# A change to a kernel

A Trainium2 kernel in raw Bass. Each change is traced through the code before it is run; then its result is given, and at the end why.

## The inputs

From the reference program:

~~~python
kernel_name = 'mk_decoder_preln_d2_seqx_r8_1ef056'
~~~

The reference program's inputs, by name, type and shape:

~~~text
x: float32 [4, 256, 128]
ctx_1024: float32 [4, 256, 128]
mask_BxS2_bk0: bool [4, 256]
L0_attn_in_proj_w: float32 [128, 772]
L0_attn_conv_w: float32 [512, 1, 4]
L0_attn_conv_b: float32 [512]
L0_attn_dt_bias: float32 [4]
L0_attn_A_log: float32 [4]
L0_attn_D: float32 [4]
L0_attn_norm_w: float32 [256]
L0_attn_out_proj_w: float32 [256, 128]
L0_xattn_ln_x_w: float32 [128]
L0_xattn_ln_x_b: float32 [128]
L0_xattn_ln_l_w: float32 [128]
L0_xattn_ln_l_b: float32 [128]
L0_xattn_Wq: float32 [128, 512]
L0_xattn_Wkv: float32 [128, 1024]
L0_xattn_q_scale: float32 [64]
L0_xattn_k_scale: float32 [64]
L0_xattn_Wo: float32 [512, 128]
L0_xattn_ln_o_w: float32 [128]
L0_xattn_ln_o_b: float32 [128]
L0_ffn_wf: float32 [128, 128]
L0_ffn_uf: float32 [128, 128]
L0_ffn_bf: float32 [128]
L0_ffn_wi: float32 [128, 128]
L0_ffn_ui: float32 [128, 128]
L0_ffn_bi: float32 [128]
L0_ffn_wc: float32 [128, 128]
L0_ffn_uc: float32 [128, 128]
L0_ffn_bc: float32 [128]
L0_ffn_wo: float32 [128, 128]
L0_ffn_uo: float32 [128, 128]
L0_ffn_bo: float32 [128]
L0_ffn_in_c: float32 [128]
L1_attn_qw: float16 [128, 128]
L1_attn_kw: float16 [128, 128]
L1_attn_vw: float16 [128, 128]
L1_attn_ow: float16 [128, 128]
L1_xattn_wq: float32 [128, 128]
L1_xattn_wk: float32 [128, 128]
L1_xattn_wv: float32 [128, 128]
L1_xattn_wo: float32 [128, 128]
L1_ffn_gate_w: float32 [16, 128]
L1_ffn_ws_in: float32 [128, 128]
L1_ffn_vs_in: float32 [128, 128]
L1_ffn_ws_out: float32 [128, 128]
L1_ffn_e_win: float32 [16, 128, 64]
L1_ffn_e_vin: float32 [16, 128, 64]
L1_ffn_e_wout: float32 [16, 64, 128]
~~~

## The kernel

This version passes the check below. Parts that the changes do not touch are left out, as marked.

~~~python
from contextlib import ExitStack
import concourse.bass as bass
from concourse import mybir
F32 = mybir.dt.float32
F16 = mybir.dt.float16
BF16 = mybir.dt.bfloat16
U8 = mybir.dt.uint8
U32 = mybir.dt.uint32
I32 = mybir.dt.int32
ALU = mybir.AluOpType
ACT = mybir.ActivationFunctionType
AX = mybir.AxisListType
P = 128
B = 4
S = 256
D = 128
NT = B * S // P
# ... lines 18 to 21 left out
XH = 8
XD = 64
XC = 4
AH = 16
AD = 8
TOPC = 5
E = 16
TOPE = 4
HC = 9
PADE = E + 4
SPEC_M = [("in_w", 772), ("conv_w", 16), ("conv_b", 4), ("dt_bias", 4), ("a_log", 4), ("skip", 2), ("norm_w", 2), ("out_w", 256)]
SPEC_X = [("lnx_w", 1), ("lnx_b", 1), ("lnl_w", 1), ("lnl_b", 1), ("q_scale", 1), ("k_scale", 1), ("wq", 512), ("wkv", 1024), ("wo", 512),
          ("lno_w", 128), ("lno_b", 128), ("q_scale_row", 64), ("k_scale_row", 64)]
SPEC_F = [("wf", 128), ("uf", 128), ("wi", 128), ("ui", 128), ("wc", 128), ("uc", 128), ("wo", 128), ("uo", 128),
          ("bf", 1), ("bi", 1), ("bc", 1), ("bo", 1), ("in_c", 1)]
SPEC_A = [("qw", 128), ("kw", 128), ("vw", 128), ("ow", 128)]
SPEC_C = [("wq", 128), ("wk", 128), ("wv", 128), ("wo", 128)]
SPEC_E = [("gate", 16), ("ws_in", 128), ("vs_in", 128), ("e_win", 1024), ("e_vin", 1024), ("w_out", 1152)]
SPEC_K = [("ident", 128), ("ones", 128), ("tri", 128), ("gmask", 384), ("dft", 768), ("idft", 512), ("keep", 1), ("sixteen", 1),
          ("jmod", 8), ("bd", 128), ("permute", 128)]
SPEC_R = [("cos", 256), ("sin", 256)]
SPEC_H = [("ident", 128), ("selq1", 512), ("selq2", 512), ("selk1", 512), ("selk2", 512)]
SPEC_B = [("ident", 128), ("mask_row", 128), ("mask_col", 128), ("expand", 1024)]
# ... lines 45 to 47 left out
    at, out = 0, {}
# ... lines 49 to 55 left out
        self.number = {}
    def add(self, key):
        assert key not in self.number, key
        self.number[key] = len(self.number)
        return self.number[key]
def decoder(nc, io, stages=6):
    ctx = ExitStack()
    with ctx:
# ... lines 64 to 68 left out
        for_act, for_vec = Uses(0), Uses(4)
        def pbank(uses, key, n=512):
            b = uses.first + uses.number[key] % 4
            return ps[:, b * 512:b * 512 + n]
        w_m, w_x, w_f = sb("w_m", [P, width(SPEC_M)]), sb("w_x", [P, width(SPEC_X)]), sb("w_f", [P, width(SPEC_F)])
        w_k = sb("w_k", [P, width(SPEC_K)])
        M, X0, F, K = columns(w_m, SPEC_M), columns(w_x, SPEC_X), columns(w_f, SPEC_F), columns(w_k, SPEC_K)
        ident = K["ident"]
# ... lines 77 to 79 left out
        uT = [sb(f"uT{i}", [P, B, S]) for i in range(2)]
# ... lines 81 to 88 left out
        XTOP = 13664
        WA = 24128
        WB = 12800
        regA, regB = sb("regA", [P, WA]), sb("regB", [P, WB])
        class Carve:
            def __init__(self, region, size, at=0):
                self.region, self.size, self.at = region, size, at
            def f32(self, n):
                a = self.region[:, self.at:self.at + n]
                self.at += n
                assert self.at <= self.size, (self.at, self.size)
                return a
            def f16(self, n):
                return self.f32(n // 2).bitcast(F16)
            def bf16(self, n):
                return self.f32(n // 2).bitcast(BF16)
# ... lines 105 to 149 left out
        A1, C1, R, KH, KB = columns(w_a, SPEC_A), columns(w_c, SPEC_C), columns(w_r, SPEC_R), columns(w_h, SPEC_H), columns(w_b, SPEC_B)
        above = a.at
# ... lines 152 to 167 left out
        mneg = a.f16(2 * 2 * 4 * 128).rearrange("p (v q j c) -> p v q j c", v=2, q=2, j=4)
        oc1 = a.f32(2 * 256).rearrange("p (v n) -> p v n", v=2)
        or1 = a.f32(2 * 256).rearrange("p (v q n) -> p v q n", v=2, q=2)
        rec1 = a.f32(B * 32).rearrange("p (b q h) -> p b q h", b=B, q=2)
# ... lines 172 to 178 stand in the diff
        top = a.f32(B * 8).rearrange("p (b n) -> p b n", b=B)
        topi = a.f32(B * 8).rearrange("p (b n) -> p b n", b=B).bitcast(U32)
        topf = a.f32(B * 8).rearrange("p (b n) -> p b n", b=B)
        tope = a.f32(B * 8).rearrange("p (b n) -> p b n", b=B)
        ntop = a.f32(B)
        tsum = a.f32(B)
        trec = a.f32(B)
        delta = a.f32(B * 8).rearrange("p (b n) -> p b n", b=B)
        deli = a.f32(B * 8).rearrange("p (b n) -> p b n", b=B).bitcast(U32)
        delm = a.f32(B * 8).rearrange("p (b n) -> p b n", b=B).bitcast(U32)
        delf = a.f32(B * 8).rearrange("p (b n) -> p b n", b=B)
        hit = a.f32(B * 5 * 8).rearrange("p (b k j) -> p b k j", b=B, k=5)
        hitw = a.f32(B * 5 * 8).rearrange("p (b k j) -> p b k j", b=B, k=5)
        roll = a.f32(B * 8).rearrange("p (b j) -> p b j", b=B)
        mbd = a.f32(B * 128).rearrange("p (b h j) -> p b h j", b=B, h=16)
        place = a.f32(B * 512).rearrange("p (b t h r) -> p b t h r", b=B, t=2, h=2)
        a = Carve(regA, XTOP)
        hid = a.f32(HC * 1024).rearrange("p (c t) -> p c t", c=HC)
        sil = a.f32(2 * 512).rearrange("p (v n) -> p v n", v=2)
        hmul = a.f32(2 * 512).rearrange("p (v n) -> p v n", v=2)
        gex = a.f32(NT * E).rearrange("p (t e) -> p t e", t=NT)
        gde = a.f32(NT * E).rearrange("p (t e) -> p t e", t=NT)
        gpad = a.f32(NT * PADE).rearrange("p (t e) -> p t e", t=NT)
        grep = a.f32(NT * PADE).rearrange("p (t e) -> p t e", t=NT)
        gtop = a.f32(NT * 8).rearrange("p (t e) -> p t e", t=NT)
        gfind = a.f32(NT * 8).rearrange("p (t e) -> p t e", t=NT)
        gsum = a.f32(NT)
        grec = a.f32(NT)
        comb = a.f32(NT * E).rearrange("p (t e) -> p t e", t=NT)
        comr = a.f32(2 * NT * E).rearrange("p (v t e) -> p v t e", v=2, t=NT)
        comb3 = a.bf16(NT * 48).rearrange("p (t s e) -> p t s e", t=NT, s=3)
        combT = a.bf16(1024)
        bb = Carve(regB, WB)
        w_e = bb.f32(width(SPEC_E))
        G = columns(w_e, SPEC_E)
        va1 = bb.f32(NT * AH * 32).rearrange("p (t h n) -> p t h n", t=NT, h=AH)
        kr = bb.f32(2 * 512).rearrange("p (h b n) -> p h b n", h=2, b=B)
        vr = bb.f32(2 * 512).rearrange("p (h b n) -> p h b n", h=2, b=B)
        vo = bb.f32(1024).rearrange("p (b n) -> p b n", b=B)
        pr = bb.f32(3 * 512).rearrange("p (f n) -> p f n", f=3)
        names = ["x_in", "m_in", "k_in", "c_in", "xw_in", "f_in", "a_in", "h_in", "r_in", "b_in", "c1_in", "e_in", "mask_in", "stored"]
        x_in, m_in, k_in, c_in, xw_in, f_in, a_in, h_in, r_in, b_in, c1_in, e_in, mask_in, stored = [sem(n) for n in names]
        act_full, act_free, vec_full, vec_free = sem("act_full"), sem("act_free"), sem("vec_full"), sem("vec_free")
# ... lines 222 to 270 left out
        for step, s, tile in ORDER:
# ... lines 272 to 274 left out
        for n in range(4 * B + 4):
            b, i = n // 4, n % 4
            if b + 1 < B:
                AORDER.append(("row", b + 1, i))
# ... lines 279 to 283 left out
                AORDER.append(("back", (n - 2) // 4, (n - 2) % 4))
            if b + 1 < B and i == 3:
                AORDER.append(("stack", b + 1, 0))
            if n >= 4 and i == 2:
# ... lines 288 to 295 stand in the diff
        den_ready, decay_ready, msq_ready, rms_ready = sem("den_ready"), sem("decay_ready"), sem("msq_ready"), sem("rms_ready")
        sq_ready, ssq_ready, rnk_ready = sem("sq_ready"), sem("ssq_ready"), sem("rnk_ready")
        val_ones, vac_mask, shift_ready = sem("val_ones"), sem("vac_mask"), sem("shift_ready")
# ... lines 299 to 301 left out
        place_zero, prod_ready, mbd_ready, corr_diff, corr_exp = sem("place_zero"), sem("prod_ready"), sem("mbd_ready"), sem("corr_diff"), sem("corr_exp")
        gpad_set, comb_ready = sem("gpad_set"), sem("comb_ready")
        res_ready, rest_ready = sem("res_ready"), sem("rest_ready")
        @block.tensor
        def _(pe):
            def act_bank(key):
                n = for_act.add(key)
                if n >= 4:
                    pe.wait_ge(act_free, n - 3)
                return pbank(for_act, key)
            def vec_bank(key):
                n = for_vec.add(key)
                if n >= 4:
                    pe.wait_ge(vec_free, n - 3)
                return pbank(for_vec, key)
            def act_has(key):
                pe.wait_ge(act_free, for_act.number[key] + 1)
            def vec_has(key):
                pe.wait_ge(vec_free, for_vec.number[key] + 1)
            def rows_turn(k, b):
                pe.wait_ge(ln_rows, 4 * k + b + 1)
                t = act_bank(("uT", k, b))
                for hf in range(2):
                    last = pe.transpose(t[:, hf * P:(hf + 1) * P], urow[ROW[k]][:, 2 * b + hf, :], ident)
                last.then_inc(act_full, 1)
            def values(s, tile):
                if s == 0:
                    act_has(("uT", 1, tile // 2))
                else:
                    vec_has(("uT", 2, tile // 2))
# ... lines 332 to 334 left out
            def head_rows(s, tile):
                u = UNIT[s, tile]
                if s == 0:
                    act_has(("uT", 1, tile // 2))
                else:
                    vec_has(("uT", 2, tile // 2))
                t = vec_bank(("kr", u))
                w = X0["wq"] if s == 2 else X0["wkv"][:, 0:512]
                pe.matmul(t, (uT[0] if s else cnT)[:, tile // 2, tile % 2 * P:(tile % 2 + 1) * P], w, start=True, stop=True).then_inc(vec_full, 1)
            def head_turn(s, tile):
# ... lines 345 to 349 left out
                last.then_inc(act_full, 1)
                if s == 2:
                    t = act_bank(("qT", u)).bitcast(F16)
                    for c in range(XC):
                        last = pe.transpose(t[:, c * P:(c + 1) * P], parts[:, u % 2, 1024 + c * P:1024 + (c + 1) * P], ident16)
                    last.then_inc(act_full, 1)
            def corr_rows(name, b):
                t = act_bank(("cr", name, b))
                for hf in range(2):
# ... lines 359 to 370 stand in the diff
            pe.wait_ge(m_in, 16)
            act_has(("uT", 0, B - 1))
            t = vec_bank("dt")
            for tile in range(NT):
                last = pe.matmul(t[:, tile * MH:(tile + 1) * MH], uT[0][:, tile // 2, tile % 2 * P:(tile % 2 + 1) * P],
                                 M["in_w"][:, 768:772], start=True, stop=True)
            last.then_inc(vec_full, 1)
            for kind, b, c in ORDER:
                h = c
                if kind == "in":
                    t = vec_bank(("in", b, c)) if c >= 2 else act_bank(("in", b, c))
                    pe.matmul(t, M["in_w"][:, c * P:(c + 1) * P], uT[0][:, 2 * b:2 * b + 2, :], start=True, stop=True)\
                      .then_inc(vec_full if c >= 2 else act_full, 1)
                elif kind == "cum":
# ... lines 385 to 388 left out
                    pe.matmul(t[:, :, 1, :], K["ones"], da[:, 0::2, :], start=False, stop=True).then_inc(vec_full, 1)
# ... lines 390 to 406 left out
                elif kind == "front":
                    pe.wait_ge(conv_ready, 4 * (b // 2) + 2)
                    t = vec_bank(("xrow", b))
                    for hf in range(2):
                        for c in range(2):
                            at = b * S + hf * P
# ... lines 413 to 452 left out
                elif kind == "sim":
# ... lines 454 to 457 left out
                    at = b % 2 * S
# ... lines 459 to 464 left out
                elif kind == "pv":
# ... lines 466 to 472 left out
                    at = h % 2 * 64
# ... lines 474 to 477 left out
                    last.then_inc(vec_full, 1)
                elif kind == "result":
# ... lines 480 to 485 left out
                    last.then_inc(vec_full, 1)
                elif kind == "corr_rows":
                    if b == "k" and h == 0:
                        pe.wait_ge(c1_in, 16)
                    corr_rows(b, h)
                elif kind == "corr_vo":
                    act_has(("cr", "v", B - 1))
                    for bp in range(2):
                        t = act_bank(("vo", bp))
                        for i in range(2):
                            for hf in range(2):
                                at = (2 * i + hf) * P
                                last = pe.matmul(t[:, at:at + P], vr[:, hf, 2 * bp + i, :], C1["wo"], start=True, stop=True)
# ... lines 499 to 505 stand in the diff
                    for hf in range(2):
                        last = pe.transpose(t[:, hf * P:(hf + 1) * P], urow[ROW[3]][:, 2 * b + hf, :], ident)
                    last.then_inc(vec_full, 1)
                elif kind == "gates":
                    if b == 0:
                        pe.wait_ge(f_in, 16)
                    vec_has(("uT", 3, b))
                    fi, g = act_bank(("fi", b)), act_bank(("g", b))
# ... lines 514 to 519 left out
                    last.then_inc(act_full, 2)
# ... lines 521 to 563 left out
            for kind, b, i in AORDER:
# ... lines 565 to 612 left out
                elif kind == "pv":
# ... lines 614 to 621 left out
                    last.then_inc(act_full, 1)
                elif kind == "back":
# ... lines 624 to 627 left out
                    last.then_inc(vec_full, 1)
                elif kind == "turn":
                    vec_has(("aback", b, 3))
                    t = act_bank(("oT1", b))
                    for qt in range(2):
                        last = pe.transpose(t[:, qt * P:(qt + 1) * P], or1[:, b % 2, qt, :], ident)
                    last.then_inc(act_full, 1)
                else:
                    act_has(("oT1", b))
                    t = vec_bank(("out4", b))
                    for qt in range(2):
                        last = pe.matmul(t[:, qt * P:(qt + 1) * P], oT1[:, b % 2, qt * P:(qt + 1) * P], wa32[:, 384:512], start=True, stop=True)
# ... lines 640 to 691 stand in the diff
                    pe.matmul(t, w1, uT[0][:, 2 * p:2 * p + 2, :], start=True, stop=True).then_inc(act_full, 1)
# ... lines 693 to 711 stand in the diff
            steps = 0
            def after(ins):
                nonlocal steps
                steps += 1
                ins.then_inc(act_step, 1)
                act.wait_ge(act_step, steps)
            def full(key):
                act.wait_ge(act_full, for_act.number[key] + 1)
            def vec_bank_full(key):
                act.wait_ge(vec_full, for_vec.number[key] + 1)
            def vec_bank_read(key):
                act.wait_ge(vec_free, for_vec.number[key] + 1)
            def copy_out(key, dst, src, scale=1.0):
                full(key)
                act.activation(dst, src, ACT.Copy, scale=scale).then_inc(act_free, 1)
            def copy_uT(k, b):
                copy_out(("uT", k, b), uT[ROW[k]][:, b, :], pbank(for_act, ("uT", k, b), S))
            def values(s, tile):
# ... lines 730 to 732 left out
                act.activation(dst, pbank(for_act, key).rearrange("p (c s d) -> p c s d", c=XC, s=2), ACT.Copy,
                               scale=maskf[:, tile:tile + 1] if s == 0 else 1.0).then_inc(act_free, 1)
# ... lines 735 to 740 left out
            def head_lead(s, tile):
# ... lines 742 to 748 left out
                if s == 2:
                    rows = sqr[:, u % 2, :].rearrange("p (h d) -> p h d", h=XH).unsqueeze(2).broadcast_to([P, XH, 2, XD])
                    dst = parts[:, u % 2, 0:1024].rearrange("p (h s d) -> p h s d", h=XH, s=2)
                else:
                    rows = sqr[:, u % 2, :].rearrange("p (c s d) -> p c s d", c=XC, s=2)
                    dst = parts[:, u % 2, 0:1024].rearrange("p (c s d) -> p c s d", c=XC, s=4)[:, :, 0::3, :]
                act.activation(dst, rows, ACT.Copy).then_inc(lead_parts, 1)
            def head_turned(s, tile):
                u = UNIT[s, tile]
                at = (tile % 4 if s else tile) * P
# ... lines 759 to 761 left out
            def corr_rows(name, b):
                copy_out(("cr", name, b), {"q": qr, "k": kr, "v": vr}[name][:, :, b, :],
                         pbank(for_act, ("cr", name, b), 256).rearrange("p (h n) -> p h n", h=2))
# ... lines 765 to 858 left out
            for p in range(2):
# ... lines 860 to 863 left out
                for k in range(2):
                    act.wait_ge(rope_ready, 2 * p + k + 1)
                    act.activation(qh[:, k, 0, p * 512:(p + 1) * 512], rot[:, k, 0, :], ACT.Copy).then_inc(lead_ready, 1)
# ... lines 867 to 869 left out
            for kind, b, i in AORDER:
# ... lines 871 to 875 left out
                elif kind == "col":
                    for part in range(3):
                        key = ("col", b, i, part)
                        full(key)
                        act.activation(pT1[:, n % 3, part * 512:(part + 1) * 512], pbank(for_act, key), ACT.Exp, scale=1.0 / 11.3125)\
                           .then_inc(act_free, 1)
                elif kind == "pv":
                    if n >= 2:
                        vec_bank_full(("aback", (n - 2) // 4, (n - 2) % 4))
                    copy_out(("apv", b, i), oc1[:, n % 2, :], pbank(for_act, ("apv", b, i), 256))
                elif kind == "turn":
                    if b >= 2:
                        vec_bank_full(("out4", b - 2))
# ... lines 889 to 915 stand in the diff
                        vec_bank_read(used[-2])
                    act.activation(sil[:, len(used) % 2, :], pbank(for_act, key), ACT.Silu).then_inc(act_free, 1)
                    used.append(("cw" if c < 8 else "vin", p, c))
        @block.vector
        def _(vec):
            steps = 0
            def after(ins):
                nonlocal steps
                steps += 1
                ins.then_inc(vec_step, 1)
                vec.wait_ge(vec_step, steps)
            def full(key):
                vec.wait_ge(vec_full, for_vec.number[key] + 1)
            def own(key):
                vec.wait_ge(vec_free, for_vec.number[key] + 1)
            def act_read(key):
                vec.wait_ge(act_free, for_act.number[key] + 1)
            def var(k, b, src):
                vec.bn_stats(stats[:, k, 2 * b, :], src[:, 2 * b, :])
                after(vec.bn_stats(stats[:, k, 2 * b + 1, :], src[:, 2 * b + 1, :]))
                vec.bn_aggr(mv[:, k, 2 * b, :], stats[:, k, 2 * b, :])
                vec.bn_aggr(mv[:, k, 2 * b + 1, :], stats[:, k, 2 * b + 1, :]).then_inc(ln_var, 1)
            def rows(k, b, src):
                vec.wait_ge(ln_rstd, 4 * k + b + 1)
                for t in (2 * b, 2 * b + 1):
                    last = vec.tensor_scalar(urow[ROW[k]][:, t, :], src[:, t, :], mv[:, k, t, 0:1], rstd[:, k, t:t + 1],
                                             ALU.subtract, ALU.mult)
                last.then_inc(ln_rows, 1)
            def residual(key, b):
                full(key)
                xb = x[:, 2 * b:2 * b + 2, :]
                vec.tensor_tensor(xb, xb, pbank(for_vec, key, 256).rearrange("p (t n) -> p t n", t=2), ALU.add).then_inc(vec_free, 1)
                own(key)
# ... lines 949 to 980 left out
                vec.tensor_tensor(row, pbank(for_vec, ("kr", u)).rearrange("p (h d) -> p h d", h=XH),
                                  rnk[:, s, tile, :].unsqueeze(2).broadcast_to([P, XH, XD]), ALU.mult).then_inc(vec_free, 1)
# ... lines 983 to 1037 left out
                    vec.tensor_tensor(gm, pbank(for_vec, ("G", b), 384), K["gmask"], ALU.mult).then_inc(vec_free, 1)
# ... lines 1039 to 1163 left out
            for kind, b, i in AORDER:
                n = 4 * b + i
                if kind == "row":
                    for part in range(3):
# ... lines 1168 to 1170 left out
                        vec.tensor_reduce(dst, pbank(for_vec, key).rearrange("p (j k) -> p j k", j=heads), AX.X, ALU.max).then_inc(vec_free, 1)
                    if i == 3:
                        own(key)
                        if b >= 2:
                            vec.wait_ge(act_full, for_act.number[("st2", b - 2, 1)] + 1)
# ... lines 1176 to 1179 left out
                elif kind == "back":
                    key = ("aback", b, i)
                    full(key)
                    t = pbank(for_vec, key, 256).rearrange("p (q j n) -> p q j n", q=2, j=4)
                    d = rec1[:, b, :, 4 * i:4 * i + 4].unsqueeze(3)
                    after(vec.reciprocal(d, t[:, :, :, AD:AD + 1]))
                    o = or1[:, b % 2, :, :].rearrange("p q (j i d) -> p q j i d", j=4, i=4)[:, :, :, i, :]
                    vec.tensor_tensor(o, t[:, :, :, 0:AD], d.broadcast_to([P, 2, 4, AD]), ALU.mult).then_inc(vec_free, 1)
                elif kind == "out":
                    residual(("out4", b), b)
                    var(5, b, x)
# ... lines 1191 to 1265 stand in the diff
                    act_read(("hin", p, c))
                    if c == 8:
                        vec.tensor_tensor(o, sil[:, n % 2, :], pbank(for_vec, ("vin", p, c)), ALU.mult).then_inc(vec_free, 1)
                    else:
                        vec.tensor_tensor(hmul[:, n % 2, :], sil[:, n % 2, :], pbank(for_vec, ("vin", p, c)), ALU.mult).then_inc(vec_free, 1)
                        full(("cw", p, c))
# ... lines 1272 to 1278 stand in the diff
        def _(pool):
            steps = 0
            def after(ins):
                nonlocal steps
                steps += 1
                ins.then_inc(pool_step, 1)
                pool.wait_ge(pool_step, steps)
            def root(dst, tmp, src, n, eps, done):
                after(pool.tensor_scalar(tmp, src, eps, None, ALU.add))
                pool.tensor_tensor(dst, tmp, half[:, 0:n], ALU.pow).then_inc(done, 1)
            def norm_root(k, b):
                pool.wait_ge(ln_var, 4 * k + b + 1)
                root(rstd[:, k, 2 * b:2 * b + 2], rtmp[:, k, 2 * b:2 * b + 2], mv[:, k, 2 * b:2 * b + 2, 1], 2, EPS, ln_rstd)
# ... lines 1292 to 1326 left out
            for b in range(B):
                norm_root(4, b)
            for n in range(4):
                pool.wait_ge(lead_ready, n + 1)
                p, k = n // 2, n % 2
                pool.tensor_tensor(qh[:, k, 1, p * 512:(p + 1) * 512], rot[:, k, 0, :], qh[:, k, 0, p * 512:(p + 1) * 512], ALU.subtract)\
                    .then_inc(rest_ready, 1)
            after(pool.memset(mneg, 0.0))
            pool.sem_inc(mneg_zero, 1)
            pool.memset(va1[:, :, :, 2 * AD:32], 0.0)
# ... lines 1337 to 1350 stand in the diff
                                   (mask8, "mask", mask_in), (w_f, "f", f_in)):
                sp.dma_start(dst[:], io[src]).then_inc(done, 16)
            sp.wait_ge(ln_var, 4 * 2 + B)
            for dst, src, done in ((w_c, "c", c1_in), (w_a, "a", a_in), (w_r, "r", r_in), (w_h, "h", h_in), (w_b, "b", b_in)):
                sp.dma_start(dst, io[src]).then_inc(done, 16)
            if stages >= 6:
                sp.wait_ge(vec_full, for_vec.number[("out1", B - 1)] + 1)
                sp.dma_start(w_e, io["e"]).then_inc(e_in, 16)
            for b in range(B):
                sp.wait_ge(res_ready, b + 1 if stages >= 6 else 4)
                sp.dma_start(io["out"][:, 2 * b:2 * b + 2, :], x[:, 2 * b:2 * b + 2, :]).then_inc(stored, 16)
            sp.wait_ge(stored, 16 * B)
def program(nc, arrays, stages=6):
# ... lines 1364 to 1371 left out
def kernel(**inputs):
# ... lines 1373 to 1377 left out
    def pack(spec, parts):
        cols = []
# ... lines 1380 to 1383 left out
        return np.ascontiguousarray(np.concatenate(cols, axis=1))
# ... lines 1385 to 1402 left out
    corr = pack(SPEC_C, {n: w["L1_xattn_" + n] for n, _ in SPEC_C})
# ... lines 1404 to 1417 left out
    dft = np.stack([cos, sin_mid, cos_mid], axis=1).reshape(2, P, 3, P).transpose(1, 0, 2, 3)
# ... lines 1419 to 1453 left out
~~~

## The check

Each version is built for the chip and then run in the instruction-level simulator with its race detector on. The run must end, and the outputs must be finite and agree with the reference within bounds. A version can fail by a data race, a semaphore race, a deadlock, NaN or inf, wrong values, a read of memory that it has not written, or a refusal by the build. The simulator fills memory that was never written with NaN and refuses most reads of bytes that still belong to an earlier tile.

## Change 1, to the kernel above

~~~diff
--- before.py
+++ after.py
@@ -172,7 +172,7 @@
         a = Carve(regA, WA, above)
         oT1 = a.f32(2 * 256).rearrange("p (v n) -> p v n", v=2)
         pT1 = a.f32(3 * 1536).rearrange("p (v n) -> p v n", v=3)
-        a = Carve(regA, XTOP)
+        a = Carve(regA, WA, above)
         qr = a.f32(2 * 512).rearrange("p (h b n) -> p h b n", h=2, b=B)
         sab = a.f32(2 * 512).rearrange("p (f n) -> p f n", f=2)
         prod = a.f32(2 * 512).rearrange("p (f n) -> p f n", f=2)
@@ -288,8 +288,13 @@
                 AORDER.append(("turn", b - 1, 0))
             if n >= 4 and i == 3:
                 AORDER.append(("out", b - 1, 0))
-        EORDER = [("up", 0, 8), ("turn", 0, 0)] + [("up", 0, c) for c in range(8)] + [("up", 1, c) for c in (8, 0, 1, 2)]
-        EORDER += [("down", 0, 0), ("down", 0, 1)] + [("up", 1, c) for c in range(3, 8)] + [("down", 1, 2), ("down", 1, 3)]
+        EORDER = [(step, p, 0) for step, p in (
+            ("rows5", 0), ("turn5", 0), ("rows5", 1), ("queries", 0), ("turn5", 1), ("spectra", 0), ("queries", 1), ("delays", 0),
+            ("spectra", 1), ("weights", 0), ("delays", 1), ("mix", 0), ("weights", 1), ("out5", 0), ("mix", 1), ("rows6", 0), ("out5", 1),
+            ("turn6", 0), ("logits", 0), ("rows6", 1))]
+        EORDER += [("up", 0, 8), ("turn6", 1, 0), ("choice", 0, 0), ("logits", 1, 0)] + [("up", 0, c) for c in range(4)] + [("choice", 1, 0)]
+        EORDER += [("up", 0, c) for c in range(4, 8)] + [("up", 1, c) for c in (8, 0, 1)] + [("down", 0, 0), ("down", 0, 1)]
+        EORDER += [("up", 1, c) for c in range(2, 8)] + [("down", 1, 2), ("down", 1, 3)]
         da_ready, conv_ready, w_ready, gated, ysq_ready = sem("da_ready"), sem("conv_ready"), sem("w_ready"), sem("gated"), sem("ysq_ready")
         tap_ready, lead_parts, parts_ready, q_scaled, ident16_set = sem("tap_ready"), sem("lead_parts"), sem("parts_ready"), sem("q_scaled"), sem("ident16_set")
         dt_abs, dt_log, ea_ready = sem("dt_abs"), sem("dt_log"), sem("ea_ready")
@@ -359,12 +364,12 @@
                     src = (uT[1] if name == "q" else cT)[:, b, hf * P:(hf + 1) * P]
                     last = pe.matmul(t[:, hf * P:(hf + 1) * P], src, C1["w" + name], start=True, stop=True)
                 last.then_inc(act_full, 1)
-            def spectrum(name, f):
-                t = act_bank(("fk", f)) if name == "k" else vec_bank(("fq", f))
+            def spectrum(f):
+                t = act_bank(("fk", f))
                 for hf in range(2):
                     at = hf * 384 + f * P
-                    last = pe.matmul(t, K["dft"][:, at:at + P], (kr if name == "k" else qr)[:, hf, :, :], start=(hf == 0), stop=(hf == 1))
-                last.then_inc(act_full if name == "k" else vec_full, 1)
+                    last = pe.matmul(t, K["dft"][:, at:at + P], kr[:, hf, :, :], start=(hf == 0), stop=(hf == 1))
+                last.then_inc(act_full, 1)
             pe.wait_ge(k_in, 16)
             for b in range(B):
                 rows_turn(0, b)
@@ -499,7 +504,7 @@
                         last.then_inc(act_full, 1)
                 elif kind == "corr_spectra":
                     for f in range(3):
-                        spectrum("k", f)
+                        spectrum(f)
                 elif kind == "turn3":
                     pe.wait_ge(ln_rows, 4 * 3 + b + 1)
                     t = vec_bank(("uT", 3, b))
@@ -640,52 +645,57 @@
                     last.then_inc(vec_full, 1)
             if stages < 5:
                 return
-            for b in range(B):
-                rows_turn(5, b)
-            for b in range(B):
-                act_has(("uT", 5, b))
-                corr_rows("q", b)
-            act_has(("cr", "q", B - 1))
-            for f in range(2):
-                spectrum("q", f)
-            for bp in range(2):
-                t = vec_bank(("corr", bp))
-                pe.wait_ge(prod_ready, 1)
-                for b in range(2):
-                    at = (2 * bp + b) * P
-                    pe.matmul(t[:, b * S:(b + 1) * S], prod[:, 0, at:at + P], K["idft"][:, 0:S], start=True, stop=False)
-                    last = pe.matmul(t[:, b * S:(b + 1) * S], prod[:, 1, at:at + P], K["idft"][:, S:2 * S], start=False, stop=True)
-                last.then_inc(vec_full, 1)
-            pe.wait_ge(mbd_ready, 1)
-            t = act_bank("mix")
-            for b in range(B):
-                last = pe.matmul(t[:, b * P:(b + 1) * P], mbd[:, b, :, :].rearrange("p h j -> p (h j)"), K["permute"], start=True, stop=True)
-            last.then_inc(act_full, 1)
-            act_has("mix")
-            for b in range(B):
-                t = vec_bank(("out5", b))
-                for tile in range(2):
-                    for hf in range(2):
-                        last = pe.matmul(t[:, tile * P:(tile + 1) * P], place[:, b, tile, hf, :], vo[:, b, hf * P:(hf + 1) * P],
-                                         start=(hf == 0), stop=(hf == 1))
-                last.then_inc(vec_full, 1)
-            if stages < 6:
-                return
-            pe.wait_ge(e_in, 16)
-            for b in range(B):
-                rows_turn(6, b)
-            act_has(("uT", 6, B - 1))
-            t = act_bank("gl")
-            for tile in range(NT):
-                last = pe.matmul(t[:, tile * E:(tile + 1) * E], uT[0][:, tile // 2, tile % 2 * P:(tile % 2 + 1) * P], G["gate"], start=True, stop=True)
-            last.then_inc(act_full, 1)
             for kind, p, c in EORDER:
-                if kind == "turn":
-                    pe.wait_ge(comb_ready, 1)
-                    t = vec_bank("cbT").bitcast(BF16)
-                    for tile in range(NT):
-                        last = pe.transpose(t[0:48, tile * P:(tile + 1) * P], comb3[:, tile, :, :].rearrange("p s e -> p (s e)"), KB["ident"])
+                pair = (2 * p, 2 * p + 1)
+                if kind in ("turn5", "turn6"):
+                    for b in pair:
+                        rows_turn(int(kind[-1]), b)
+                elif kind == "queries":
+                    for b in pair:
+                        act_has(("uT", 5, b))
+                        corr_rows("q", b)
+                elif kind == "spectra":
+                    act_has(("cr", "q", pair[1]))
+                    t = vec_bank(("fq", p))
+                    for f in range(2):
+                        for hf in range(2):
+                            at = hf * 384 + f * P
+                            last = pe.matmul(t[:, f * S:(f + 1) * S], K["dft"][:, at:at + P], qr[:, hf, 2 * p:2 * p + 2, :],
+                                             start=(hf == 0), stop=(hf == 1))
                     last.then_inc(vec_full, 1)
+                elif kind == "delays":
+                    t = vec_bank(("corr", p))
+                    pe.wait_ge(prod_ready, p + 1)
+                    for b in range(2):
+                        at = (2 * p + b) * P
+                        pe.matmul(t[:, b * S:(b + 1) * S], prod[:, 0, at:at + P], K["idft"][:, 0:S], start=True, stop=False)
+                        last = pe.matmul(t[:, b * S:(b + 1) * S], prod[:, 1, at:at + P], K["idft"][:, S:2 * S], start=False, stop=True)
+                    last.then_inc(vec_full, 1)
+                elif kind == "mix":
+                    pe.wait_ge(mbd_ready, p + 1)
+                    t = act_bank(("mix", p))
+                    for b in pair:
+                        last = pe.matmul(t[:, b % 2 * P:(b % 2 + 1) * P], mbd[:, b, :, :].rearrange("p h j -> p (h j)"), K["permute"],
+                                         start=True, stop=True)
+                    last.then_inc(act_full, 1)
+                elif kind == "out5":
+                    act_has(("mix", p))
+                    for b in pair:
+                        t = vec_bank(("out5", b))
+                        for tile in range(2):
+                            for hf in range(2):
+                                last = pe.matmul(t[:, tile * P:(tile + 1) * P], place[:, b, tile, hf, :], vo[:, b, hf * P:(hf + 1) * P],
+                                                 start=(hf == 0), stop=(hf == 1))
+                        last.then_inc(vec_full, 1)
+                elif kind == "logits":
+                    if p == 0:
+                        pe.wait_ge(e_in, 16)
+                    act_has(("uT", 6, pair[1]))
+                    t = act_bank(("gl", p))
+                    for tile in range(4):
+                        last = pe.matmul(t[:, tile * E:(tile + 1) * E], uT[0][:, 2 * p + tile // 2, tile % 2 * P:(tile % 2 + 1) * P],
+                                         G["gate"], start=True, stop=True)
+                    last.then_inc(act_full, 1)
                 elif kind == "up":
                     w1, w3 = (G["e_win"][:, c * P:(c + 1) * P], G["e_vin"][:, c * P:(c + 1) * P]) if c < 8 else (G["ws_in"], G["vs_in"])
                     t = act_bank(("hin", p, c))
@@ -693,19 +703,24 @@
                     t = vec_bank(("vin", p, c))
                     pe.matmul(t, w3, uT[0][:, 2 * p:2 * p + 2, :], start=True, stop=True).then_inc(vec_full, 1)
                     if c < 8:
-                        vec_has("cbT")
+                        vec_has(("cbT", p))
                         t = vec_bank(("cw", p, c))
                         pe.matmul(t, KB["expand"][0:48, c * P:(c + 1) * P], combT[0:48, p * 512:(p + 1) * 512], start=True, stop=True)\
                           .then_inc(vec_full, 1)
-                else:
-                    b = c
-                    vec_has(("cw", b // 2, 7))
-                    t = vec_bank(("out6", b))
+                elif kind == "choice":
+                    pe.wait_ge(comb_ready, p + 1)
+                    t = vec_bank(("cbT", p)).bitcast(BF16)
+                    for tile in range(4):
+                        last = pe.transpose(t[0:48, tile * P:(tile + 1) * P], comb3[:, 4 * p + tile, :, :].rearrange("p s e -> p (s e)"), KB["ident"])
+                    last.then_inc(vec_full, 1)
+                elif kind == "down":
+                    vec_has(("cw", p, 7))
+                    t = vec_bank(("out6", c))
                     for hf in range(2):
-                        at = b * S + hf * P
-                        for c in range(HC):
-                            last = pe.matmul(t[:, hf * P:(hf + 1) * P], hid[:, c, at:at + P], G["w_out"][:, c * P:(c + 1) * P],
-                                             start=(c == 0), stop=(c == HC - 1))
+                        at = c * S + hf * P
+                        for k in range(HC):
+                            last = pe.matmul(t[:, hf * P:(hf + 1) * P], hid[:, k, at:at + P], G["w_out"][:, k * P:(k + 1) * P],
+                                             start=(k == 0), stop=(k == HC - 1))
                     last.then_inc(vec_full, 1)
         @block.scalar
         def _(act):
@@ -889,27 +904,31 @@
                     copy_out(("oT1", b), oT1[:, b % 2, :], pbank(for_act, ("oT1", b), 256))
             if stages < 5:
                 return
-            for b in range(B):
-                copy_uT(5, b)
-            for b in range(B):
-                corr_rows("q", b)
-            act.wait_ge(corr_diff, 1)
-            act.activation(tope[:, :, 0:TOPC], delta[:, :, 0:TOPC], ACT.Exp).then_inc(corr_exp, 1)
-            full("mix")
-            act.wait_ge(place_zero, 1)
-            mix = pbank(for_act, "mix").rearrange("p (b t g) -> p b t g", b=B, t=2)
-            for hf in range(2):
-                last = act.activation(place[:, :, :, hf, hf::2], mix, ACT.Copy)
-            last.then_inc(act_free, 1)
-            if stages < 6:
-                return
-            for b in range(B):
-                copy_uT(6, b)
-            full("gl")
-            act.activation(gex, pbank(for_act, "gl", NT * E).rearrange("p (t e) -> p t e", t=NT), ACT.Exp, scale=-1.0).then_inc(act_free, 1)
             used = []
             for kind, p, c in EORDER:
-                if kind == "up":
+                pair = (2 * p, 2 * p + 1)
+                if kind in ("turn5", "turn6"):
+                    for b in pair:
+                        copy_uT(int(kind[-1]), b)
+                elif kind == "queries":
+                    for b in pair:
+                        corr_rows("q", b)
+                elif kind == "weights":
+                    act.wait_ge(corr_diff, p + 1)
+                    act.activation(tope[:, 2 * p:2 * p + 2, 0:TOPC], delta[:, 2 * p:2 * p + 2, 0:TOPC], ACT.Exp).then_inc(corr_exp, 1)
+                elif kind == "mix":
+                    full(("mix", p))
+                    if p == 0:
+                        act.wait_ge(place_zero, 1)
+                    mix = pbank(for_act, ("mix", p), 256).rearrange("p (b t g) -> p b t g", b=2, t=2)
+                    for hf in range(2):
+                        last = act.activation(place[:, 2 * p:2 * p + 2, :, hf, hf::2], mix, ACT.Copy)
+                    last.then_inc(act_free, 1)
+                elif kind == "logits":
+                    full(("gl", p))
+                    act.activation(gex[:, 4 * p:4 * p + 4, :], pbank(for_act, ("gl", p), 4 * E).rearrange("p (t e) -> p t e", t=4), ACT.Exp,
+                                   scale=-1.0).then_inc(act_free, 1)
+                elif kind == "up":
                     key = ("hin", p, c)
                     full(key)
                     if len(used) >= 2:
@@ -1191,75 +1210,80 @@
             if stages < 5:
                 vec.sem_inc(res_ready, 4)
                 return
-            for b in range(B):
-                rows(5, b, x)
-            act_read(("fk", 2))
-            full(("fq", 0))
-            full(("fq", 1))
-            aq, bq = pbank(for_vec, ("fq", 0)), pbank(for_vec, ("fq", 1))
-            vec.tensor_tensor(sab[:, 0, :], aq, pr[:, 0, :], ALU.mult)
-            after(vec.scalar_tensor_tensor(out=sab[:, 1, :], in0=bq, scalar=K["keep"], in1=pr[:, 1, :], op0=ALU.mult, op1=ALU.mult))
-            after(vec.tensor_tensor(prod[:, 0, :], sab[:, 0, :], sab[:, 1, :], ALU.add))
-            vec.scalar_tensor_tensor(out=sab[:, 0, :], in0=aq, scalar=K["keep"], in1=pr[:, 1, :], op0=ALU.mult, op1=ALU.mult).then_inc(vec_free, 1)
-            vec.tensor_tensor(sab[:, 1, :], bq, pr[:, 2, :], ALU.mult).then_inc(vec_free, 1)
-            own(("fq", 1))
-            vec.tensor_tensor(prod[:, 1, :], sab[:, 1, :], sab[:, 0, :], ALU.subtract).then_inc(prod_ready, 1)
-            for bp in range(2):
-                key = ("corr", bp)
-                full(key)
-                for b in (2 * bp, 2 * bp + 1):
-                    c = pbank(for_vec, key)[:, b % 2 * S:(b % 2 + 1) * S]
-                    after(vec.max(top[:, b, :], c))
-                    last = vec.max_index(topi[:, b, :], top[:, b, :], c)
-                last.then_inc(vec_free, 1)
-            own(("corr", 1))
-            vec.tensor_tensor(delta[:, :, 0:TOPC], top[:, :, 0:TOPC], top[:, :, 0:1].broadcast_to([P, B, TOPC]), ALU.subtract).then_inc(corr_diff, 1)
-            after(vec.tensor_scalar(delm, topi, 7, None, ALU.bitwise_and))
-            after(vec.tensor_copy(delf, delm))
-            after(vec.tensor_tensor(hit, delf[:, :, 0:TOPC].unsqueeze(3).broadcast_to([P, B, TOPC, 8]),
-                                    K["jmod"].unsqueeze(1).unsqueeze(1).broadcast_to([P, B, TOPC, 8]), ALU.is_equal))
-            vec.wait_ge(corr_exp, 1)
-            after(vec.tensor_reduce(tsum, tope[:, :, 0:TOPC], AX.X, ALU.add))
-            vec.reciprocal(trec, tsum)
-            after(vec.tensor_tensor(hitw, hit, tope[:, :, 0:TOPC].unsqueeze(3).broadcast_to([P, B, TOPC, 8]), ALU.mult))
-            after(vec.tensor_reduce(roll, hitw.rearrange("p b k j -> p b j k"), AX.X, ALU.add))
-            after(vec.tensor_tensor(roll, roll, trec.unsqueeze(2).broadcast_to([P, B, 8]), ALU.mult))
-            for b in range(B):
-                last = vec.tensor_tensor(mbd[:, b, :, :], roll[:, b, :].unsqueeze(1).broadcast_to([P, 16, 8]),
-                                         K["bd"].rearrange("p (h j) -> p h j", h=16), ALU.mult)
-            last.then_inc(mbd_ready, 1)
-            for b in range(B):
-                residual(("out5", b), b)
-                var(6, b, x)
-            if stages < 6:
-                vec.sem_inc(res_ready, 4)
-                return
-            for b in range(B):
-                rows(6, b, x)
-            act_read("gl")
-            after(vec.tensor_scalar(gde, gex, 1.0, None, ALU.add))
-            vec.wait_ge(gpad_set, 1)
-            after(vec.reciprocal(gpad[:, :, 0:E], gde))
-            for t in range(NT):
-                last = vec.max(gtop[:, t, :], gpad[:, t, :])
-            after(last)
-            vec.tensor_copy(gfind[:, :, 0:TOPE], gtop[:, :, 0:TOPE])
-            after(vec.tensor_reduce(gsum, gtop[:, :, 0:TOPE], AX.X, ALU.add))
-            for t in range(NT):
-                vec.match_replace(grep[:, t, :], gfind[:, t, :], gpad[:, t, :], 0.0)
-            after(vec.reciprocal(grec, gsum))
-            after(vec.tensor_tensor(comb, gpad[:, :, 0:E], grep[:, :, 0:E], ALU.subtract))
-            after(vec.tensor_tensor(comb, comb, grec.unsqueeze(2).broadcast_to([P, NT, E]), ALU.mult))
-            after(vec.tensor_copy(comb3[:, :, 0, :], comb))
-            after(vec.tensor_tensor(comr[:, 0], comb, comb3[:, :, 0, :], ALU.subtract))
-            after(vec.tensor_copy(comb3[:, :, 1, :], comr[:, 0]))
-            after(vec.tensor_tensor(comr[:, 1], comr[:, 0], comb3[:, :, 1, :], ALU.subtract))
-            vec.tensor_copy(comb3[:, :, 2, :], comr[:, 1]).then_inc(comb_ready, 1)
             n = 0
             for kind, p, c in EORDER:
-                if kind == "turn":
-                    full("cbT")
-                    vec.tensor_copy(combT[0:48, :], pbank(for_vec, "cbT").bitcast(BF16)[0:48, :]).then_inc(vec_free, 1)
+                pair = (2 * p, 2 * p + 1)
+                two, tiles = slice(2 * p, 2 * p + 2), slice(4 * p, 4 * p + 4)
+                if kind in ("rows5", "rows6"):
+                    for b in pair:
+                        rows(int(kind[-1]), b, x)
+                elif kind == "spectra":
+                    key, cols = ("fq", p), slice(p * S, (p + 1) * S)
+                    full(key)
+                    if p == 0:
+                        act_read(("fk", 2))
+                    aq, bq = pbank(for_vec, key)[:, 0:S], pbank(for_vec, key)[:, S:2 * S]
+                    vec.tensor_tensor(sab[:, 0, cols], aq, pr[:, 0, cols], ALU.mult)
+                    after(vec.scalar_tensor_tensor(out=sab[:, 1, cols], in0=bq, scalar=K["keep"], in1=pr[:, 1, cols], op0=ALU.mult, op1=ALU.mult))
+                    after(vec.tensor_tensor(prod[:, 0, cols], sab[:, 0, cols], sab[:, 1, cols], ALU.add))
+                    vec.scalar_tensor_tensor(out=sab[:, 0, cols], in0=aq, scalar=K["keep"], in1=pr[:, 1, cols], op0=ALU.mult, op1=ALU.mult)
+                    vec.tensor_tensor(sab[:, 1, cols], bq, pr[:, 2, cols], ALU.mult).then_inc(vec_free, 1)
+                    own(key)
+                    vec.tensor_tensor(prod[:, 1, cols], sab[:, 1, cols], sab[:, 0, cols], ALU.subtract).then_inc(prod_ready, 1)
+                elif kind == "delays":
+                    key = ("corr", p)
+                    full(key)
+                    for b in pair:
+                        row = pbank(for_vec, key)[:, b % 2 * S:(b % 2 + 1) * S]
+                        after(vec.max(top[:, b, :], row))
+                        last = vec.max_index(topi[:, b, :], top[:, b, :], row)
+                    last.then_inc(vec_free, 1)
+                    own(key)
+                    vec.tensor_tensor(delta[:, two, 0:TOPC], top[:, two, 0:TOPC], top[:, two, 0:1].broadcast_to([P, 2, TOPC]), ALU.subtract)\
+                       .then_inc(corr_diff, 1)
+                    after(vec.tensor_scalar(delm[:, two, :], topi[:, two, :], 7, None, ALU.bitwise_and))
+                    after(vec.tensor_copy(delf[:, two, :], delm[:, two, :]))
+                    after(vec.tensor_tensor(hit[:, two], delf[:, two, 0:TOPC].unsqueeze(3).broadcast_to([P, 2, TOPC, 8]),
+                                            K["jmod"].unsqueeze(1).unsqueeze(1).broadcast_to([P, 2, TOPC, 8]), ALU.is_equal))
+                elif kind == "weights":
+                    vec.wait_ge(corr_exp, p + 1)
+                    after(vec.tensor_reduce(tsum[:, two], tope[:, two, 0:TOPC], AX.X, ALU.add))
+                    vec.reciprocal(trec[:, two], tsum[:, two])
+                    after(vec.tensor_tensor(hitw[:, two], hit[:, two], tope[:, two, 0:TOPC].unsqueeze(3).broadcast_to([P, 2, TOPC, 8]), ALU.mult))
+                    after(vec.tensor_reduce(roll[:, two], hitw[:, two].rearrange("p b k j -> p b j k"), AX.X, ALU.add))
+                    after(vec.tensor_tensor(roll[:, two], roll[:, two], trec[:, two].unsqueeze(2).broadcast_to([P, 2, 8]), ALU.mult))
+                    for b in pair:
+                        last = vec.tensor_tensor(mbd[:, b, :, :], roll[:, b, :].unsqueeze(1).broadcast_to([P, 16, 8]),
+                                                 K["bd"].rearrange("p (h j) -> p h j", h=16), ALU.mult)
+                    last.then_inc(mbd_ready, 1)
+                elif kind == "out5":
+                    for b in pair:
+                        residual(("out5", b), b)
+                        var(6, b, x)
+                elif kind == "choice":
+                    act_read(("gl", p))
+                    after(vec.tensor_scalar(gde[:, tiles], gex[:, tiles], 1.0, None, ALU.add))
+                    vec.wait_ge(gpad_set, 1)
+                    after(vec.reciprocal(gpad[:, tiles, 0:E], gde[:, tiles]))
+                    for t in range(4 * p, 4 * p + 4):
+                        last = vec.max(gtop[:, t, :], gpad[:, t, :])
+                    after(last)
+                    vec.tensor_copy(gfind[:, tiles, 0:TOPE], gtop[:, tiles, 0:TOPE])
+                    after(vec.tensor_reduce(gsum[:, tiles], gtop[:, tiles, 0:TOPE], AX.X, ALU.add))
+                    for t in range(4 * p, 4 * p + 4):
+                        vec.match_replace(grep[:, t, :], gfind[:, t, :], gpad[:, t, :], 0.0)
+                    after(vec.reciprocal(grec[:, tiles], gsum[:, tiles]))
+                    share, rest = comb[:, tiles], comr[:, :, tiles]
+                    after(vec.tensor_tensor(share, gpad[:, tiles, 0:E], grep[:, tiles, 0:E], ALU.subtract))
+                    after(vec.tensor_tensor(share, share, grec[:, tiles].unsqueeze(2).broadcast_to([P, 4, E]), ALU.mult))
+                    after(vec.tensor_copy(comb3[:, tiles, 0, :], share))
+                    after(vec.tensor_tensor(rest[:, 0], share, comb3[:, tiles, 0, :], ALU.subtract))
+                    after(vec.tensor_copy(comb3[:, tiles, 1, :], rest[:, 0]))
+                    after(vec.tensor_tensor(rest[:, 1], rest[:, 0], comb3[:, tiles, 1, :], ALU.subtract))
+                    vec.tensor_copy(comb3[:, tiles, 2, :], rest[:, 1]).then_inc(comb_ready, 1)
+                    key = ("cbT", p)
+                    full(key)
+                    vec.tensor_copy(combT[0:48, p * 512:(p + 1) * 512], pbank(for_vec, key, 256).bitcast(BF16)[0:48, :]).then_inc(vec_free, 1)
                 elif kind == "up":
                     o = hid[:, c, p * 512:(p + 1) * 512]
                     full(("vin", p, c))
@@ -1272,7 +1296,7 @@
                         own(("vin", p, c))
                         vec.tensor_tensor(o, hmul[:, n % 2, :], pbank(for_vec, ("cw", p, c)), ALU.mult).then_inc(vec_free, 1)
                     n += 1
-                else:
+                elif kind == "down":
                     residual(("out6", c), c)
                     vec.sem_inc(res_ready, 1)
         @block.gpsimd
@@ -1337,14 +1361,15 @@
             pool.memset(va1[:, :, :, AD:2 * AD], 1.0).then_inc(va1_ones, 1)
             if stages < 5:
                 return
-            pool.wait_ge(vec_full, for_vec.number[("out4", B - 1)] + 1)
-            pool.memset(place, 0.0).then_inc(place_zero, 1)
-            for k in range(5, stages + 1):
-                for b in range(B):
-                    norm_root(k, b)
-                if k == 6:
-                    pool.memset(gpad[:, :, E:PADE], -1.0)
-                    pool.memset(gfind[:, :, TOPE:8], -1.0).then_inc(gpad_set, 1)
+            for b in range(B):
+                norm_root(5, b)
+            after(pool.memset(place, 0.0))
+            pool.sem_inc(place_zero, 1)
+            after(pool.memset(gpad[:, :, E:PADE], -1.0))
+            after(pool.memset(gfind[:, :, TOPE:8], -1.0))
+            pool.sem_inc(gpad_set, 1)
+            for b in range(B):
+                norm_root(6, b)
         @block.sync
         def _(sp):
             for dst, src, done in ((x, "x", x_in), (w_k, "k", k_in), (w_m, "m", m_in), (cx, "ctx", c_in), (w_x, "xw", xw_in),
~~~

### Trace

1. Hunks in order.
- Carve: `qr` … `place` move from column 0 of `regA` to `above`, the start of `oT1` and `pT1`.
- `EORDER`: stages 5 and 6 become one list of steps per pair p of batches.
- PE: `spectrum` serves only "k"; the straight blocks become branches with keys `("fq", p)`, `("corr", p)`, `("mix", p)`, `("gl", p)`, `("cbT", p)`; `down` loops over k.
- Act: the same split for copies, `Exp`, `place` and `gex`.
- Vec: slices `two`, `tiles`, `cols`; `prod_ready`, `corr_diff`, `mbd_ready` and `comb_ready` count to 2.
- Pool: the wait on `out4` goes; both memset groups come after `norm_root(5, …)`, and the pool waits for each memset.

2. Space. The group is 3×1024 for `qr`, `sab`, `prod`, 4×32 for the tops, 4+4+4, 4×32 for the deltas, 160+160+32, 512 and 2048: 6252 words. `oT1` and `pT1` took 512+4608 = 5120, so the group reaches 1132 words further. The limit is `WA = 24128`, so `above` must be at most 17876. The lines that carve up to `above` are left out. If the weights start at `XTOP`, with `w_h` and `w_b` two bytes wide as their use with `mneg` in fp16 and `comb3` in bf16 suggests, `above` is at most 13664+512+512+512+1088+704 = 16992 and the end at most 23244. The exact total cannot be formed; this remains a small risk of a Python assertion.

3. Does the second-pair router now overwrite live correlation data? `hid` starts at column 0 and its carve ends at 9216+1024+1024+128+128+160+160+64+64+8+8+128+256+192+512 = 13072, within `XTOP`. The correlation buffers sit at `above`; provided `above` is past `XTOP`, early `hid` or `gpad` writes do not meet `place`, `prod` or `mbd`.

4. Can the moved buffers be written while attention still uses those bytes? The pool's place memset follows `norm_root(5, 3)`, which waits for `ln_var` 24. That comes from `var(5, 3, x)`, behind `residual(("out4", 3), 3)`, whose `full` needs the last PE matmul of attention. The Trainium skill's tensor page says matmuls complete in program order, so all reads of `pT1`, `or1`, `oc1` and `oT1` are over. The removed wait on `vec_full` is thus covered by a later event. The same chain covers `gpad` and `gfind`, laid over attention buffers in the carve from column 0. `qr` is written only after `cr`, which follows `ln_rows` 21, itself after all of vec's AORDER.

5. PSUM turn order. Act keys on PE: `uT5,0`, `uT5,1`, `cr q0`, `q1`, `uT5,2`, `uT5,3`, `q2`, `q3`, `mix0`, `mix1`, `uT6,0`, `uT6,1`, `gl0`, `hin(0,8)`, `uT6,2`, `uT6,3`, `gl1`, `hin(0,0)` on. Act walks the same list and frees once per key, so `act_free` at n-3 names the right bank. Vec keys: `fq0`, `corr0`, `fq1`, `corr1`, `out5` 0–3, `vin(0,8)`, `cbT0`, `vin(0,0)`, `cw(0,0)` on; vec frees in that sequence. `spectra` releases once for a key that now holds both spectra: only the multiply by `pr[:, 2, cols]` carries `then_inc(vec_free, 1)`, and it is the last PSUM read. The count agrees.

6. Do the waits form a cycle? Vec delays 0 raises `corr_diff` to 1; act weights 0 answers with `corr_exp` 1; vec weights 0 raises `mbd_ready` 1; PE mix 0 follows. PE passes delays 1 first, needing `prod_ready` 2, which vec raises in spectra 1 ahead of weights 0. Act does mix 0 before weights 1; mix 0 needs only `mbd_ready` 1. Vec reaches weights 1 after delays 1, so `corr_diff` 2 is raised. PE out5 0 needs `mix0` read; `place_zero` depends only on stage 4.

7. Later steps. Vec rows6 0 waits for `ln_rstd` 26, from pool's `norm_root(6, 1)` after out5 0. PE puts up (0,8) before turn6 1; vec does rows6 1 before up (0,8), so PE's transposes get `ln_rows` 28. Vec choice 0 reads `gl0`, raises `comb_ready` 1, then waits for `cbT0`, which PE issues after turn6 1, already supplied. Choice 1 comes after up (0,3) on both engines, and `gl1` has long been read by act. `cw` for p=1 waits for `("cbT", 1)`. No cycle.

8. Values of the spectra. `qr[:, hf, 2p:2p+2, :]` has 2×128 = 256 columns, filling `t[:, f*S:(f+1)*S]`; two spectra fill one 512-word bank. Does f=1's start destroy f=0? The PSUM page says the first matmul clears bits and not data over the bank, and the f=0 group has already stopped; its sums survive. `cols` for p=1 is 256:512, the same columns as batches 2 and 3 in `pr`, and `at = (2p+b)*P` reads 256 and 384. Correct.

9. `sab` reuse: the sum into `prod[:, 0]` is waited for by `after` before `sab[:, 0, cols]` is rewritten; `own(key)` precedes the subtraction. `prod_ready` p+1 is raised by that subtraction, so PE sees both halves.

10. Mix: 2·2·64 = 256 columns match `pbank(…, 256)`; `place[:, 2p:2p+2, :, hf, hf::2]` is 2×2×64. Act waits for `place_zero` once, before the first write, and the zeroing is complete when that semaphore rises. The second pair writes other batches while PE reads the first.

11. Choice: `tiles` is 0:4 then 4:8. `cbT` holds 4×128 bf16, equal to 256 words bitcast; the destination `p*512` is read by `cw` with the same slice. `gpad` pad columns are ready through `gpad_set`. `match_replace` fills all of `grep`. Each dependent vec step stands behind `after`, as the Vector page's warning on same-engine reads demands.

12. Up and down. Up p=0 reads `uT[0]` batches 0 and 1, covered by logits 0's `act_has(("uT", 6, 1))`; p=1 comes after logits 1. Down 0 follows up (1,1), and `vec_has(("cw", 0, 7))` implies every earlier `hid` write of p=0, c=8 included. Residual `out6` touches `x` only after rows6 read it on vec. `used[-2]` and `sil` parity follow the same up order on act and vec.

13. Weighing: no fault found in the printed code. The riskiest new access is the zeroing of `place` over `pT1` without its old wait, closed by `norm_root`'s `pool.wait_ge(ln_var, 4 * k + b + 1)` at 24. The unseen start of `above` leaves the main doubt. The forecast is that this version passes.

Verdict before the run: it passes the check (chance of passing: 87 in 100).

### Result

The version passed the check.

## Why change 1 passed

A near version deadlocked:

~~~text
DeadlockException: Deadlock detected!
simulate(): machine quiescent with 6 timeline(s) still parked — deadlock:
  Core 0: DVE waits for ACT, ACT waits for PE, PE waits for DVE.
  Core 0: DVE is stuck at I-4783 (TensorScalarPtr, kernel.py:1265): act_free (Sem115) is 263 and must be >= 268. ACT I-3518 (Activation, kernel.py:936) would add 1, but comes 1 instruction after I-3517, where ACT is stuck; 13 more instructions would add to it.
[cut]
~~~

From that version to this one:

~~~diff
--- before.py
+++ after.py
@@ -292,6 +292,6 @@
             ("rows5", 0), ("turn5", 0), ("rows5", 1), ("queries", 0), ("turn5", 1), ("spectra", 0), ("queries", 1), ("delays", 0),
             ("spectra", 1), ("weights", 0), ("delays", 1), ("mix", 0), ("weights", 1), ("out5", 0), ("mix", 1), ("rows6", 0), ("out5", 1),
-            ("turn6", 0), ("rows6", 1))]
-        EORDER += [("up", 0, 8), ("choice", 0, 0), ("turn6", 1, 0)] + [("up", 0, c) for c in range(4)] + [("choice", 1, 0)]
+            ("turn6", 0), ("logits", 0), ("rows6", 1))]
+        EORDER += [("up", 0, 8), ("turn6", 1, 0), ("choice", 0, 0), ("logits", 1, 0)] + [("up", 0, c) for c in range(4)] + [("choice", 1, 0)]
         EORDER += [("up", 0, c) for c in range(4, 8)] + [("up", 1, c) for c in (8, 0, 1)] + [("down", 0, 0), ("down", 0, 1)]
         EORDER += [("up", 1, c) for c in range(2, 8)] + [("down", 1, 2), ("down", 1, 3)]
@@ -688,14 +688,14 @@
                                                  start=(hf == 0), stop=(hf == 1))
                         last.then_inc(vec_full, 1)
+                elif kind == "logits":
+                    if p == 0:
+                        pe.wait_ge(e_in, 16)
+                    act_has(("uT", 6, pair[1]))
+                    t = act_bank(("gl", p))
+                    for tile in range(4):
+                        last = pe.matmul(t[:, tile * E:(tile + 1) * E], uT[0][:, 2 * p + tile // 2, tile % 2 * P:(tile % 2 + 1) * P],
+                                         G["gate"], start=True, stop=True)
+                    last.then_inc(act_full, 1)
                 elif kind == "up":
-                    if c == 8:
-                        if p == 0:
-                            pe.wait_ge(e_in, 16)
-                        act_has(("uT", 6, pair[1]))
-                        t = act_bank(("gl", p))
-                        for tile in range(4):
-                            last = pe.matmul(t[:, tile * E:(tile + 1) * E], uT[0][:, 2 * p + tile // 2, tile % 2 * P:(tile % 2 + 1) * P],
-                                             G["gate"], start=True, stop=True)
-                        last.then_inc(act_full, 1)
                     w1, w3 = (G["e_win"][:, c * P:(c + 1) * P], G["e_vin"][:, c * P:(c + 1) * P]) if c < 8 else (G["ws_in"], G["vs_in"])
                     t = act_bank(("hin", p, c))
@@ -925,9 +925,9 @@
                         last = act.activation(place[:, 2 * p:2 * p + 2, :, hf, hf::2], mix, ACT.Copy)
                     last.then_inc(act_free, 1)
+                elif kind == "logits":
+                    full(("gl", p))
+                    act.activation(gex[:, 4 * p:4 * p + 4, :], pbank(for_act, ("gl", p), 4 * E).rearrange("p (t e) -> p t e", t=4), ACT.Exp,
+                                   scale=-1.0).then_inc(act_free, 1)
                 elif kind == "up":
-                    if c == 8:
-                        full(("gl", p))
-                        act.activation(gex[:, 4 * p:4 * p + 4, :], pbank(for_act, ("gl", p), 4 * E).rearrange("p (t e) -> p t e", t=4), ACT.Exp,
-                                       scale=-1.0).then_inc(act_free, 1)
                     key = ("hin", p, c)
                     full(key)
~~~

The fragile place is the second router choice, which now sits inside the first pair's up steps. On the vector engine `("choice", 1, 0)` begins with `act_read(("gl", p))`. On the tensor engine the same step begins with `pe.wait_ge(comb_ready, p + 1)`, so that engine issues no later up step until the vector engine has finished the weights. The logits of pair 1 must therefore be issued and read earlier. `("logits", 1, 0)`, listed before `("up", 0, 0)` to `("up", 0, 3)`, does that.

In the near version the logits were made inside `("up", 1, 8)`, behind choice 1 and the up steps 4 to 7. After `("hin", 0, 3)` the remaining scalar releases run `hin` 4, 5, 6, 7 and then `gl` 1, five in all: 263 to 268, the message's two numbers. Behind I-3518, likely `hin` 4, come three `hin`, `gl` 1 and the nine of pair 1, which are its 13 more. DVE waited for ACT, ACT for `hin` 4 from PE, and PE for `comb_ready`.

The rule comes from the code and the message: queues run in program order, so a step must not wait, before it signals, for something listed behind another engine's wait on that signal.

The same wait would hang a chip; not run.

The trace in hindsight. The forecast was right. Step 7 decided it: choice 1 follows up (0,3) and `gl1` has already been read, exactly what the near version lacked; it did not quote the `logits` entry that ensures this. Step 13 instead named the zeroing of `place` as the riskiest access. The additions of steps 2 and 3 (6252, 23244, 13072) recount. Step 2 guessed the start of `above` and two-byte widths from left-out lines; step 3 relied on it, and step 4's attention buffers in the carve from column 0 were also unseen. The pass shows the build accepted the carve and no race was reported on `place`; it does not confirm 23244.

To carry over. When straight code is split into interleaved steps walked by several engines, list for each step what it waits for before it signals, and check that every producer stands earlier than any wait on that signal that blocks the producing engine.
